# A change to a kernel

A Trainium2 kernel in raw Bass. Each change is traced through the code before it is run; then its result is given, and at the end why.

## The inputs

The reference program's inputs, by name, type and shape:

~~~text
x: float32 [3125, 256]
src: int32 [50000]
dst: int32 [50000]
edge_attr_128: float32 [50000, 128]
edge_attr_16: float32 [50000, 16]
edge_attr_64: float32 [50000, 64]
edge_weight1: float32 [50000, 1]
L0_gnn_W_in2f: float32 [256, 256]
L0_gnn_Wf1: float32 [64, 256]
L0_gnn_bf1: float32 [256]
L0_gnn_Wf2: float32 [256, 256]
L0_gnn_bf2: float32 [256]
L0_gnn_Wo1: float32 [256, 256]
L0_gnn_bo1: float32 [256]
L0_gnn_Wo2: float32 [256, 256]
L0_gnn_bo2: float32 [256]
L0_ffn_router_w: float32 [8, 256]
L0_ffn_w1: float32 [8, 256, 256]
L0_ffn_b1: float32 [8, 256]
L0_ffn_w2: float32 [8, 256, 256]
L0_ffn_b2: float32 [8, 256]
L1_gnn_W_l: float32 [256, 256]
L1_gnn_b_l: float32 [256]
L1_gnn_W_r: float32 [256, 256]
L1_gnn_b_r: float32 [256]
L1_gnn_W_e: float32 [16, 256]
L1_gnn_att: float32 [4, 64]
L1_gnn_W_res: float32 [256, 256]
L1_gnn_bias: float32 [256]
L1_ffn_Wg: float32 [256, 8]
L1_ffn_bg: float32 [8]
L1_ffn_W1: float32 [8, 256, 1024]
L1_ffn_b1: float32 [8, 1024]
L1_ffn_W2: float32 [8, 1024, 256]
L1_ffn_b2: float32 [8, 256]
L2_gnn_W1: float32 [256, 128]
L2_gnn_b1: float32 [128]
L2_gnn_W2: float32 [128, 64]
L2_gnn_b2: float32 [64]
L2_gnn_W3: float32 [64, 128]
L2_gnn_b3: float32 [128]
L2_gnn_W4: float32 [128, 256]
L2_gnn_b4: float32 [256]
L2_ffn_Wr: float32 [256, 8]
L2_ffn_br: float32 [8]
L2_ffn_W1: float32 [8, 256, 256]
L2_ffn_b1: float32 [8, 256]
L2_ffn_g1: float32 [8, 256]
L2_ffn_be1: float32 [8, 256]
L2_ffn_m1: float32 [8, 256]
L2_ffn_v1: float32 [8, 256]
L2_ffn_W2: float32 [8, 256, 256]
L2_ffn_b2: float32 [8, 256]
L2_ffn_g2: float32 [8, 256]
L2_ffn_be2: float32 [8, 256]
L2_ffn_m2: float32 [8, 256]
L2_ffn_v2: float32 [8, 256]
L2_ffn_Wo: float32 [8, 256, 256]
L2_ffn_bo: float32 [8, 256]
L3_gnn_Wn: float32 [256, 256]
L3_gnn_bn: float32 [256]
L3_gnn_We: float32 [256, 128]
L3_gnn_be: float32 [256]
L3_gnn_attn: float32 [1, 1, 256]
L3_ffn_gate_w: float32 [256, 8]
L3_ffn_gate_b: float32 [8]
L3_ffn_w1: float32 [8, 256, 1024]
L3_ffn_b1: float32 [8, 1024]
L3_ffn_w2: float32 [8, 1024, 256]
L3_ffn_b2: float32 [8, 256]
~~~

## The kernel

This version passes the check below. Parts that the changes do not touch are left out, as marked.

~~~python
from contextlib import ExitStack
import numpy as np
import concourse.bass as bass
from concourse import mybir
F32 = mybir.dt.float32
I32 = mybir.dt.int32
BF16 = mybir.dt.bfloat16
FP16 = mybir.dt.float16
U16 = mybir.dt.uint16
ALU = mybir.AluOpType
ACT = mybir.ActivationFunctionType
AX = mybir.AxisListType
P = 128
N = 3125
D = 256
DC = D // P
E = 50000
NT = -(-N // P)
NP = NT * P
TAIL = N - (NT - 1) * P
EC = E // P
EX = E - EC * P
PAIR = 2 * P
BATCH = 4
# ... lines 25 to 29 left out
PAIRS = NB * TWO
# ... lines 31 to 36 left out
SPAN = 512
SPANS = -(-NP // SPAN)
CELLS = NT * SPANS
KEYS = CELLS + 1
ITEMS = PAIRS + NT * (SPANS - 1)
# ... lines 42 to 44 left out
def at(tensor, t, width):
    if isinstance(t, int):
        return tensor[:, t * width:(t + 1) * width]
    return tensor[:, bass.ds(t * width, width)]
class Placement:
    def __init__(self, nc, s, key, other, fields, weighted):
        self.key, self.other, self.fields, self.weighted = key, other, fields, weighted
        self.first = {}
        at_column = 0
        for name, width in fields:
# ... lines 55 to 57 left out
        self.width = at_column + META
        self.pos = self.meta = None
        self.blanked = None
        self.records = nc.dram_tensor(f"records_by_{key}", [SLOTS, self.width], F32, kind="Internal").ap()
# ... lines 62 to 64 left out
    def __init__(self, eng, sem, base=0):
        self.eng, self.sem, self.base, self.n = eng, sem, base, 0
# ... lines 67 to 80 left out
    def sb(self, name, shape, dt=F32):
        return self.ctx.enter_context(self.nc.sbuf_tensor(f"{self.name}_{name}", shape, dt))
    def ps(self, name, shape, dtype=F32):
        return self.ctx.enter_context(self.nc.psum_tensor(f"{self.name}_{name}", shape, dtype))
    def sem(self, name):
        self.sems.append(self.nc.alloc_semaphore(f"{self.name}_{name}"))
        return self.sems[-1]
# ... lines 88 to 93 left out
        self.ident = s.sb("ident", [P, P])
        self.before = s.sb("before", [P, P])
        self.ones = s.sb("ones", [P, P])
        self.zeros = s.sb("zeros", [P, 512])
        self.eps = s.sb("eps", [P, 1])
        self.columns = s.sb("columns", [P, P])
        self.rank8 = s.sb("rank8", [P, NT * EXPERTS])
        self.mean16 = s.sb("mean16", [P, NT * 16])
        self.dinv = s.sb("dinv", [P, NT])
# ... lines 103 to 111 left out
        self.counts = nc.dram_tensor("counts", [(ITEMS + P) * P, SPAN], U16, kind="Internal").ap()
# ... lines 113 to 117 left out
        if width not in self.tables:
            self.tables[width] = self.nc.dram_tensor(f"table{width}", [NP, width], F32, kind="Internal").ap()
        return self.tables[width]
def row(vector):
    return vector.rearrange("(o n) -> o n", o=1)
def column(vector):
    return vector.rearrange("(p o) -> p o", o=1)
def spread(vector):
    return row(vector).to_broadcast([P, vector.shape[0]])
# ... lines 127 to 142 left out
        self.ps = s.ps("turn", [P, 2, 512])
# ... lines 144 to 184 left out
    def turn(self, pe, net, q, k, width=D, tick=None):
# ... lines 186 to 189 left out
        for lo in range(0, width, P):
# ... lines 191 to 193 left out
    def keep(self, act, q, k, rows=P, chunks=DC):
# ... lines 195 to 199 left out
    def project(self, pe, q, k, out, weights, last=True):
# ... lines 201 to 208 left out
        index = s.sb("index", [P, P], I32)
# ... lines 210 to 256 left out
        wide, one = [P, EC + 1], [P, NT]
# ... lines 258 to 266 left out
        t["ps"] = s.ps("ps_sums", [P, 2, 512])
# ... lines 268 to 300 left out
        base, pairs, first = t["base"], t["pairs"], t["first"]
# ... lines 302 to 329 left out
        for lo, hi, p in ((0, EC, P), (EC, EC + 1, EX)):
# ... lines 331 to 345 left out
class CellNumbering:
    COLUMNS = 13
    GROUPS = EC // COLUMNS
    PARTS = 5
    ROWS = EC // PARTS
    OF_PART = ROWS // COLUMNS
    def __init__(self, s, net, shared, to, near, far, weight):
        self.to, self.near, self.far, self.weight, self.t = to, near, far, weight, shared
        assert self.COLUMNS * self.GROUPS == EC and self.OF_PART * self.COLUMNS == self.ROWS <= P and self.OF_PART % 2 == 0
        wide, cells, blocks = [P, EC + 1], [P, CELLS], [P, NT]
# ... lines 356 to 361 left out
        self.before = s.sb("cell_before", [P, P], BF16)
        self.ident = s.sb("cell_ident", [P, P], BF16)
        self.nothing = s.sb("cell_nothing", [P, KEYS], BF16)
# ... lines 365 to 380 left out
        self.ones = s.sb("cell_ones", cells)
# ... lines 382 to 386 left out
        self.first = s.sb("cell_first", blocks)
        self.end = s.sb("cell_end", blocks)
        self.ps = s.ps("cell_ps", [P, 2, 512])
# ... lines 390 to 404 left out
        bank = self.ps if c < 4 else self.t["ps"]
        lo = c % 2 * 256
# ... lines 407 to 426 left out
        for lo, hi, p in ((0, EC, P), (EC, EC + 1, EX)):
# ... lines 428 to 445 left out
        for lo, hi, p in ((0, EC, P), (EC, EC + 1, EX)):
# ... lines 447 to 454 left out
        link(dve.tensor_copy(self.count[:, :], t["ps"][:, 1, 0:CELLS]))
# ... lines 456 to 519 left out
    def tensor(self, pe, net):
# ... lines 521 to 544 left out
        for c in range(self.PARTS + 1):
            rows = self.ROWS if c < self.PARTS else P
# ... lines 547 to 555 left out
        with pe.Fori(0, self.PARTS) as i:
            with pe.Fori(0, self.OF_PART // turns) as u:
                for n in range(turns):
# ... lines 559 to 561 left out
                    for c in range(self.COLUMNS):
                        j = m * self.COLUMNS + c
                        out = self.ps[:, (n * self.COLUMNS + c) % 2, 0:CELLS]
                        own = self.ident[0:self.ROWS, bass.ds(j, 1)].to_broadcast([self.ROWS, P])
# ... lines 566 to 570 left out
class Scatter:
    def __init__(self, s, net, to, columns, ring, chunks, first=0, last=True, placed=None):
        self.to, self.a, self.columns, self.ring, self.chunks = to, net.a, columns, ring, chunks
# ... lines 574 to 578 left out
        self.loaded = [s.sem(f"loaded_{to.key}{b}") for b in range(ring)]
# ... lines 580 to 587 left out
    def load(self, sp, q, i, b):
# ... lines 589 to 591 left out
        for name, w in self.to.fields:
            c = self.to.first[name]
            rows = self.a[name][0:EC * P, :].rearrange("(p j) w -> p (j w)", p=P)
# ... lines 595 to 610 left out
    def load_left(self, sp):
        for b in range(self.ring):
            sp.wait_ge(self.scattered[b], self.chunks // self.ring * 16 * self.columns)
        for n, (j, w_j, p) in enumerate(self.left):
            rec = tiled(self.rec[n][0:p, 0:w_j * self.to.width], self.to.width)
            for name, w in self.to.fields:
                c = self.to.first[name]
                if j < EC:
                    rows = tiled(self.a[name][0:EC * P, :].rearrange("(p j) w -> p (j w)", p=P)[:, j * w:(j + w_j) * w], w)
                else:
                    rows = self.a[name][EC * P:E, :].unsqueeze(1)
# ... lines 622 to 648 left out
def batch_records(records, q, lo, hi):
    rows = records[bass.ds(q * (BATCH * P), BATCH * P), :]
# ... lines 651 to 671 left out
        ps = s.ps("ps", [P, 2, 512])
# ... lines 673 to 761 left out
def mark_nodes(eng, net, onehot, near):
    wide = [P, BATCH, P]
    return eng.tensor_tensor(tiled(onehot[:, :], P), net.columns[:, :].unsqueeze(1).to_broadcast(wide),
                             near.unsqueeze(2).to_broadcast(wide), ALU.is_equal)
class Gather:
    def __init__(self, s, net, placed, table, width, lo):
        self.net, self.placed, self.table, self.width, self.lo, self.n = net, placed, table, width, lo, placed.width - lo
        self.rec = [s.sb(f"rec{b}", [P, BATCH * self.n]) for b in range(RING)]
        self.idx = [s.sb(f"idx{b}", [P, BATCH], I32) for b in range(RING)]
        self.rows = [s.sb(f"rows{b}", [P, BATCH * width]) for b in range(RING)]
# ... lines 772 to 784 left out
    def load(self, sp, more=None):
# ... lines 786 to 801 left out
    def column(self, b, c, k=None):
        c -= self.lo
        if k is None:
            return tiled(self.rec[b][:, :], self.n)[:, :, c]
        return self.rec[b][:, k * self.n + c:k * self.n + c + 1]
# ... lines 807 to 809 left out
    def hot(self, eng, q, i, b, tick=None):
# ... lines 811 to 845 left out
    width = ps.shape[1]
    for lo in range(0, width, 512):
        n = min(512, width - lo)
        ins = pe.matmul(ps[:, lo:lo + n], net.zeros[:, 0:P], net.zeros[:, 0:n], start=opens, stop=not opens)
    return ins
BESIDE = EC // NB * NB
def l0_gnn_edges(net):
    nc, a = net.nc, net.a
    HC = D // P
    WIDE = BATCH * P
# ... lines 856 to 875 left out
        loaded = s.sem("loaded")
# ... lines 877 to 1049 left out
        loaded = s.sem("loaded")
# ... lines 1051 to 1140 left out
GROUP = UN * P
# ... lines 1142 to 1151 left out
        moe_front(net, name, logits, router, xT=xT)
# ... lines 1153 to 1155 left out
def moe_front(net, name, logits, router, keeps_tokens=False, xT=None, xn=None):
    nc, a = net.nc, net.a
    by_expert = router.shape[0] == EXPERTS
    with ExitStack() as ctx:
        s = net.scope(name + "f", ctx)
        f = Front(s)
        rows = s.sb("rows", [EXPERTS, D])
        w = s.sb("w", [P, DC * EXPERTS])
        ps = s.ps("ps", [P, 3, 512])
# ... lines 1165 to 1168 left out
        kept = s.sem("kept")
# ... lines 1170 to 1273 left out
            one = s.sb("one", [P, NT * EXPERTS])
            two = s.sb("two", [P, NT * EXPERTS])
# ... lines 1276 to 1281 left out
            ps = s.ps("ps", [P, 2, 512])
            loaded = s.sem("loaded")
# ... lines 1284 to 1421 left out
def moe_bias(net, name, mix, bias, acc):
    nc = net.nc
    with ExitStack() as ctx:
        s = net.scope(name + "b", ctx)
        rows = s.sb("rows", [EXPERTS, D])
        own = [s.sb(f"own{b}", [P, EXPERTS]) for b in range(UN)]
        ownT = [s.sb(f"ownT{b}", [EXPERTS, P]) for b in range(UN)]
        ps_t = s.ps("ps_t", [EXPERTS, 3, 512])
        ps = s.ps("ps", [P, 3, 512])
        loaded = s.sem("loaded")
        taken = s.sem("taken")
        turned = s.sem("turned")
        kept = s.sem("kept")
# ... lines 1435 to 1476 left out
def moe_experts(net, name, xT, mix, acc, layers, last):
# ... lines 1478 to 1483 left out
    with ExitStack() as ctx:
# ... lines 1485 to 1487 left out
        hT = [s.sb(f"hT{l}", [P, widths[l + 1] * GROUP]) for l in range(len(layers))]
# ... lines 1489 to 1492 left out
        own = [[s.sb(f"own{l}_{v}", [P, widths[l + 1]]) for v in range(min(2, len(vs)))]
# ... lines 1494 to 1573 left out
        def _(act):
# ... lines 1575 to 1580 left out
            with act.Fori(0, EXPERTS // 2) as i:
                for b in range(2):
# ... lines 1583 to 1590 left out
                    with act.Fori(0, NI) as g:
                        q = e * NI + g
                        for l, (_, vs, func) in enumerate(layers):
# ... lines 1594 to 1596 left out
                            for c in range(halves[l]):
                                half, m = divmod(c, widths[l + 1])
                                act.wait_ge(products, q * H + starts[l] + c + 1)
                                act.activation(hT[l][:, m * GROUP + half * PART:m * GROUP + (half + 1) * PART],
                                               ps_h[:, c % 4, 0:PART], func,
                                               bias=own[l][0][:, m:m + 1],
                                               scale=own[l][1][:, m:m + 1] if len(vs) > 1 else 1.0)\
                                    .then_inc(active, 1)
        @block.vector
        def _(dve):
# ... lines 1607 to 1617 left out
            for l, (_, vs, _) in enumerate(layers):
                if len(vs) > 1:
                    bias, gain, shift, mean, var = (t[:, :] for t in vec[l])
# ... lines 1621 to 1635 left out
SLICE = 2 * P
class Counting:
    EACH = 12
    HOTS = 3
    HALF = PAIRS // 2
    def __init__(self, s, net, groups):
        self.net, self.placed, self.groups = net, net.by_src, groups
# ... lines 1643 to 1654 left out
        self.ones = s.sb("ones_bf16", [P, P], BF16)
# ... lines 1656 to 1684 left out
    def prepare_sync(self, sp):
        for h in range(2):
            rows = self.placed.records[h * self.HALF * PAIR:(h + 1) * self.HALF * PAIR, :].rearrange("(t s) r -> t s r", s=PAIR)
            sp.dma_start(self.meta[:, h * PAIR * 2:(h + 1) * PAIR * 2].rearrange("t (s r) -> t s r", r=2),
                         rows[:, :, self.placed.far:self.placed.near + 1]).then_inc(self.meta_loaded, 16)
    def prepare_pool(self, pool):
        pool.iota(self.item_i[:, :], pattern=[[1, self.run]], base=0, channel_multiplier=0).then_inc(self.iotas, 1)
        pool.iota(self.pair_i[:, :], pattern=[[self.HALF, 2]], base=0, channel_multiplier=1).then_inc(self.iotas, 1)
        pool.iota(self.row_i[:, :], pattern=[[1, SPAN]], base=0, channel_multiplier=0).then_inc(self.iotas, 1)
    def prepare_tensor(self, pe, ps):
# ... lines 1695 to 1700 left out
        pe.matmul(ps[:, 6, 0:self.run], self.ones[0:NT, :], at(self.begun, 0, self.run), start=True, stop=True).then_inc(self.counted, 1)
# ... lines 1702 to 1786 left out
    def store(self, act, g, b, u):
        n = g * self.EACH + u
        act.wait_ge(self.total_ready, n + 2)
        act.dma_start(self.net.counts[bass.ds(n * P, P), :], self.total[b * self.EACH + u][:, :]).then_inc(self.total_stored[b], 16)
# ... lines 1791 to 1802 left out
def moe_sparse(net, name, router, bias, kind, choices, groups, w1, b1, func, w2, b2, keeps_tokens=False, counts=False):
# ... lines 1804 to 1808 left out
        moe_front(net, name, logits, router, keeps_tokens, xn=xn)
# ... lines 1810 to 1814 left out
def moe_scatter(net, name, xn, to, counting):
    nc = net.nc
    with ExitStack() as ctx:
# ... lines 1818 to 1820 left out
            ps = s.ps("ps", [P, 7, 512])
# ... lines 1822 to 1833 left out
        def _(pool):
# ... lines 1835 to 1838 left out
            for t in range(NT):
                rows = P if t < NT - 1 else TAIL
# ... lines 1841 to 1845 left out
def moe_groups(net, name, to, w1, b1, func, w2, b2, counting):
    nc, a = net.nc, net.a
    F = a[w1].shape[2]
    FC = F // P
    BANKS = FC // 2
    TILES = SLICE // P
    with ExitStack() as ctx:
# ... lines 1853 to 1855 left out
        rows = [s.sb(f"rows{b}", [P, TILES * D]) for b in range(2)]
        xT = [s.sb(f"xT{b}", [P, DC * SLICE]) for b in range(2)]
        hT = [s.sb(f"hT{b}", [P, FC * SLICE]) for b in range(2)]
# ... lines 1859 to 1867 left out
        loaded = s.sem("loaded")
# ... lines 1869 to 1892 left out
        def _(sp):
            sp.dma_start(b1_rows[:, :], a[b1].rearrange("e (c p) -> (e c) p", p=P)).then_inc(loaded, 16)
            sp.dma_start(b2_all[:, :], spread(a[b2].rearrange("e d -> (e d)"))).then_inc(loaded, 16)
            def load_in(g, i, b):
                e = expert_of(sp, g)
                sp.wait_ge(turned, g + 1)
                sp.dma_start(tiled(rows[b][:, :], D),
                             to.tokens[bass.ds(g * SLICE, SLICE), :].rearrange("(t p) d -> p t d", p=P)).then_inc(rows_loaded[b], 16)
# ... lines 1901 to 1955 left out
        def _(act):
# ... lines 1957 to 1961 left out
            def activate(g, i, b):
                e = expert_of(act, g)
                act.wait_ge(outs, (g + 1) * TILES)
                for n in range(BANKS):
                    act.wait_ge(hidden, (g + 2) * BANKS + n + 1)
                    act.sem_inc(act_tick, 1)
                    for m in (2 * n, 2 * n + 1):
                        ins = act.activation(at(hT[b], m, SLICE), ps_h[:, n, (m % 2) * SLICE:(m % 2 + 1) * SLICE], func,
                                             bias=b1_cols[:, bass.ds(e * FC + m, 1)])
# ... lines 1971 to 2028 left out
def moe_combine(net, name, to):
    nc = net.nc
    LARGEST = float(np.finfo(np.float32).max)
    with ExitStack() as ctx:
        s = net.scope(name + "o", ctx)
        rows = [s.sb(f"rows{c}", [P, NT * D]) for c in range(to.choices)]
# ... lines 2035 to 2040 left out
        def _(pool):
            for t in range(NT):
                for c in range(to.choices):
                    pool.indirect_dma_start(at(rows[c], t, D), None, to.outputs,
                                            bass.IndirectOffsetOnAxis(to.slot_out[c][:, t:t + 1], 0)).then_inc(gathered[t // UN], 16)
# ... lines 2046 to 2092 left out
def edge_means(net):
    nc = net.nc
    placed = net.by_dst
    lo = placed.first["edge_attr_16"]
    W = 17
    firsts = [sum(1 for a, _ in ATTR_PRODUCTS if a < n) for n in range(4)]
    with ExitStack() as ctx:
# ... lines 2100 to 2103 left out
        ident = s.sb("ident_bf16", [P, P], BF16)
# ... lines 2105 to 2109 left out
        ps = s.ps("ps", [P, NT * W])
        ps_t = s.ps("ps_t", [P, RING, 1024], BF16)
        ident_ready = s.sem("ident_ready")
        loaded = [s.sem(f"loaded{b}") for b in range(RING)]
# ... lines 2114 to 2119 left out
        kept = s.sem("kept")
# ... lines 2121 to 2134 left out
        def _(sp):
# ... lines 2136 to 2139 left out
            def keep(q, i, b):
                sp.wait_ge(kept, RING + q + 1)
                sp.dma_start(net.attr_parts[bass.ds(q * P, P), :], partsT[b][:, :]).then_inc(stored[b], 16)
# ... lines 2143 to 2146 left out
        def _(pe):
# ... lines 2148 to 2150 left out
            def add(q, i, b):
# ... lines 2152 to 2157 left out
                pe.wait_ge(kept, q + 1)
# ... lines 2159 to 2165 left out
        def _(act):
            act.sem_inc(kept, RING)
            def first(q, i, b):
                act.wait_ge(loaded[b], i * 16 + 16)
                act.wait_ge(turned, q + 1)
                act.activation(copies(parts[b], 0), repeated(tiled(rec[b][:, :], n)[:, :, 0:16], 0), ACT.Copy).then_inc(first_ready, 1)
            def second(q, i, b):
                act.wait_ge(rest_ready, q + 1)
                act.activation(copies(parts[b], 1), repeated(tiled(rest[b][:, :], 16), 1), ACT.Copy).then_inc(second_ready, 1)
            def keep(q, i, b):
# ... lines 2176 to 2179 left out
                act.activation(partsT[b][:, :], ps_t[:, b, 0:BATCH * P], ACT.Copy).then_inc(kept, 1)
# ... lines 2181 to 2184 left out
        def _(dve):
            link = Chain(dve, chain)
            dve.tensor_copy(ident[:, :], net.ident[:, :]).then_inc(ident_ready, 1)
# ... lines 2188 to 2201 left out
            sums = tiled(ps[:, :], W)
# ... lines 2203 to 2210 left out
def gat_edges(net, name, heads, each, table, lo, logits_of, tops=None):
    nc = net.nc
    KH = BATCH * heads
    W = heads * (each + 1)
# ... lines 2215 to 2217 left out
    with ExitStack() as ctx:
# ... lines 2219 to 2268 left out
        def _(dve):
# ... lines 2270 to 2317 left out
            def add(k):
                def step(q, i, b):
# ... lines 2320 to 2325 left out
                    for h in range(heads):
                        own = slice(h * (each + 1), (h + 1) * (each + 1))
# ... lines 2328 to 2336 left out
        def _(pe):
# ... lines 2338 to 2369 left out
            def spread(q, i, b):
                pe.wait_ge(shrink_ready, q * TWO + TWO)
                for m in range(BATCH):
                    ins = pe.matmul(at(ps_top, m, heads), at(nodehot[b], m, P), top_at(b, m // 2), start=True, stop=True)
                    if m == 0 and (not isinstance(q, int) or q):
                        ins.then_inc(g.hot_free, 1)
                ins.then_inc(spread_top, 1)
# ... lines 2377 to 2380 left out
        def _(act):
# ... lines 2382 to 2387 left out
            def turn(q, i, b):
                act.wait_ge(hot_turned, q + 1)
                act.activation(outside[b][:, :], ps_hot[:, :], ACT.Copy, bias=-HUGE, scale=HUGE)
                act.activation(nodehot[b][:, :], ps_hot[:, :], ACT.Copy).then_inc(nodehot_ready, 1)
# ... lines 2392 to 2394 left out
            def weigh(q, i, b):
# ... lines 2396 to 2399 left out
                for k in range(TWO):
                    act.wait_ge(summed, q * TWO + k + 1)
                    for m in (2 * k, 2 * k + 1):
                        out = by_head(at(weighted, m, W), each + 1)
                        for h in range(heads):
                            lo = m * g.width + h * each
                            act.activation(out[:, h, 0:each], g.rows[b][:, lo:lo + each], ACT.Copy,
                                           scale=power[b][:, m * heads + h:m * heads + h + 1])
                        ins = act.activation(out[:, :, each], at(power[b], m, heads), ACT.Copy)
# ... lines 2409 to 2411 left out
            def flush(q, i, b):
                for k in range(TWO):
# ... lines 2414 to 2418 left out
                    if tops is not None:
                        act.activation(at(tops, blk, heads), top_at(b, k), ACT.Copy).then_inc(flushed, 1)
                    act.activation(at(net.work, blk, W), total[k][:, :], ACT.Copy).then_inc(flushed, 1)
            skewed(act, (3, shrinks), (3, weigh), (0, turn), (4, flush))
class L1Logits:
    SLOPE = 0.2
    def __init__(self, net, xr, att, s, g, ps_x, nodehot, logit, logit_ready, nodehot_ready):
        self.net, self.xr, self.att, self.g = net, xr, att, g
# ... lines 2427 to 2432 left out
        self.loaded = s.sem("we_loaded")
# ... lines 2434 to 2436 left out
        self.sums = s.sem("e_sums")
        self.x_read = s.sem("x_read")
        self.bent = s.sem("bent")
# ... lines 2440 to 2447 left out
    def load_batch(self, sp, q, b):
        sp.dma_start(self.attrT[b][:, :], self.net.attr_parts[bass.ds(q * P, P), :]).then_inc(self.attr_loaded[b], 16)
# ... lines 2450 to 2470 left out
    def tensor(self, pe, q, i, b):
# ... lines 2472 to 2474 left out
        for k in range(TWO):
# ... lines 2476 to 2481 left out
            ins.then_inc(self.sums, 1)
    def vector_steps(self):
        return self.vector_early, self.vector_middle, self.vector_late, self.hot
    def join(self, dve, q, b, k):
        dve.wait_ge(self.sums, q * TWO + k + 1)
        dve.tensor_tensor(self.e[k][:, :], self.ps_x[:, k, 0:2 * D], at(self.g.rows[b], k, 2 * D), ALU.add).then_inc(self.x_read, 1)
    def bend(self, dve, q, k):
        e = self.e[k][:, :]
        dve.wait_ge(self.x_read, q * TWO + TWO + k + 1)
        dve.scalar_tensor_tensor(e, e, self.SLOPE, e, ALU.mult, ALU.max).then_inc(self.bent, 1)
# ... lines 2492 to 2499 left out
    def multiply(self, pool, q):
        for k in range(TWO):
            e = tiled(self.e[k][:, :], D)
            pool.wait_ge(self.bent, q * TWO + k + 1)
# ... lines 2504 to 2525 left out
def l1_nodes(net, xr, res, att, own_logit):
    nc, a = net.nc, net.a
    H, C = 4, 64
    W = H * (C + 1)
    table = net.table(D)
    with ExitStack() as ctx:
# ... lines 2532 to 2534 left out
        bs = {n: s.sb(n, [P, D]) for n in ("b_l", "b_r", "bias")}
# ... lines 2536 to 2540 left out
        ps = s.ps("ps", [P, 3, 2 * 512])
        loaded = s.sem("loaded")
# ... lines 2543 to 2551 left out
        def _(sp):
            for n, w in ws.items():
                sp.dma_start(w[:, :].rearrange("p (c n) -> p c n", c=DC), chunked(a[f"L1_gnn_{n}"])).then_inc(loaded, 16)
            for n, v in bs.items():
                sp.dma_start(v[:, :], spread(a[f"L1_gnn_{n}"])).then_inc(loaded, 16)
            sp.dma_start(att[:, :], spread(a["L1_gnn_att"].rearrange("h c -> (h c)"))).then_inc(loaded, 16)
# ... lines 2558 to 2563 left out
        def _(dve):
# ... lines 2565 to 2575 left out
            def residual(t, i, k):
                dve.tensor_tensor(at(res, t, D), ps[:, THIRD[k], 512:512 + D], bs["bias"][:, :], ALU.add)
# ... lines 2578 to 2596 left out
        def _(pe):
            f.start_tensor(pe)
            pe.wait_ge(loaded, 128)
            def turn(t, i, k):
# ... lines 2601 to 2603 left out
                pe.transpose(f.ps[0:16, k % 2, D:D + P], mean[k][:, :], net.ident[:, :])
                f.turn(pe, net, t, k)
            def project(t, i, k):
                pe.wait_ge(f.xT_ready, UN + t + 1)
                pe.wait_ge(joined, third_free(t))
                for n, (name, w) in enumerate(ws.items()):
# ... lines 2610 to 2613 left out
        def _(act):
            f.start_scalar(act)
            f.root(act, net)
            def keep(t, i, k):
                act.wait_ge(f.turned, UN + t + 1)
                act.wait_ge(f.projected, t + 1)
                act.activation(meanT[k][:, :], f.ps[0:16, k % 2, D:D + P], ACT.Copy)
                f.keep(act, t, k)
            skewed(act, (0, keep), ring=UN, total=NT)
def l1_finish(net, res, own_logit, top):
    nc = net.nc
    H, C = 4, 64
    W = H * (C + 1)
    with ExitStack() as ctx:
# ... lines 2628 to 2654 left out
        def _(dve):
# ... lines 2656 to 2660 left out
            dve.wait_ge(weights_ready, 1)
            link(dve.tensor_tensor(total[:, :], acc[:, :, C], top[:, :], ALU.mult))
            link(dve.tensor_tensor(total[:, :], total[:, :], own_logit[:, :], ALU.add))
            link(dve.reciprocal(total[:, :], total[:, :]))
            link(dve.tensor_tensor(top[:, :], top[:, :], total[:, :], ALU.mult))
            link(dve.tensor_tensor(own_logit[:, :], own_logit[:, :], total[:, :], ALU.mult))
            heads = low[:, :].rearrange("p (n c) -> p n c", c=C)
            link(dve.tensor_tensor(heads, acc[:, :, 0:C], every(top), ALU.mult))
            link(dve.tensor_tensor(v, v, low[:, :], ALU.add))
            dve.wait_ge(xl_loaded, 16)
            link(dve.tensor_tensor(heads, xl[:, :].rearrange("p (n c) -> p n c", c=C), every(own_logit), ALU.mult))
            link(dve.tensor_tensor(v, v, low[:, :], ALU.add))
            link(dve.tensor_scalar(low[:, :], v, 0.0, None, ALU.min))
            dve.sem_inc(to_power, 1)
# ... lines 2675 to 2697 stand in the diff
        loaded = s.sem("loaded")
        diag_ready = s.sem("diag_ready")
# ... lines 2700 to 2706 stand in the diff
        span_summed = s.sem("span_summed")
        span_scaled = s.sem("span_scaled")
        bent = s.sem("bent")
        projected = s.sem("projected")
# ... lines 2711 to 2720 stand in the diff
                    for t in range(NT):
                        n = c * SPANS + g
# ... lines 2723 to 2732 stand in the diff
            else:
# ... lines 2734 to 2743 stand in the diff
                    for t in range(NT):
                        if t % 2 == 0:
                            load_counts(sp, g, t, (c * SPANS + g) * NT + t)
        @block.tensor
        def _(pe):
            for g in range(SPANS):
                for j, t in enumerate(tiles(g)):
                    pe.wait_ge(diag_ready, t + 1)
                    if g >= 4 and j == 0:
                        pe.wait_ge(row_ready, g - 3)
# ... lines 2754 to 2773 stand in the diff
                lhsT = at(hs[c % 2], t, k_in)
                if t == 0 and n >= 2:
                    pe.wait_ge(span_scaled, n - 1)
# ... lines 2777 to 2790 stand in the diff
        def _(dve):
            for t in range(NT):
# ... lines 2793 to 2808 stand in the diff
                    return
                dve.wait_ge(projected, n + 1)
                dve.wait_ge(biased, 1)
                dve.tensor_tensor(net.x[:, 4 * g * D:4 * g * D + len(tiles(g)) * D], net.x[:, 4 * g * D:4 * g * D + len(tiles(g)) * D],
# ... lines 2813 to 2822 stand in the diff
                    take(n - 1)
            def close():
                scale(len(CONVS) * SPANS - 1)
                take(len(CONVS) * SPANS - 1)
            spans_of(visit, close)
        @block.gpsimd
# ... lines 2829 to 2835 stand in the diff
                    for t in range(1, NT, 2):
                        load_counts(pool, g, t, (c * SPANS + g) * NT + t)
        @block.scalar
        def _(act):
            for g in range(SPANS):
# ... lines 2841 to 2856 stand in the diff
                if c == 3:
                    return
# ... lines 2859 to 2873 stand in the diff
                    take(n - 1)
            spans_of(visit, lambda: None)
def gcn_nodes(net, name, out, weights):
    nc, a = net.nc, net.a
    n = a[weights].shape[1]
    with ExitStack() as ctx:
        s = net.scope(name, ctx)
        f = Front(s)
        w = s.sb("w", [P, DC * n])
        ps = s.ps("ps", [P, 3, 512])
        loaded = s.sem("loaded")
        out_done = s.sem("out_done")
        pe_tick = s.sem("pe_tick")
        block = ctx.enter_context(nc.Block())
        @block.sync
        def _(sp):
            sp.dma_start(w[:, :].rearrange("p (c n) -> p c n", c=DC), chunked(a[weights])).then_inc(loaded, 16)
        @block.vector
        def _(dve):
# ... lines 2893 to 2896 left out
            def take_out(t, i, k):
                dve.wait_ge(f.projected, UN + t + 1)
                dve.tensor_scalar(at(out, t, n), ps[:, THIRD[k], 0:n], at(net.dinv, t, 1), None, ALU.mult).then_inc(out_done, 1)
# ... lines 2900 to 2919 left out
def l2_gnn(net):
    hs = [net.work[:, n * NT * P:(n + 1) * NT * P] for n in range(2)]
    gcn_nodes(net, "l2a", hs[0], "L2_gnn_W1")
    gcn_dense(net, hs)
class L3Logits:
    SLOPE = 0.01
    def __init__(self, net, wide, s, g, ps_x, nodehot, logit, logit_ready, nodehot_ready):
        self.net, self.wide, self.g, self.logit, self.logit_ready = net, wide, g, logit, logit_ready
# ... lines 2928 to 2951 left out
    def vector_middle(self, dve, q, i, b):
        self.g.wait_rows(dve, i, b)
        dve.wait_ge(self.step, 2 * q + 1)
        dve.tensor_tensor(self.edge[:, :], self.edge[:, :], tiled(self.g.rows[b][:, :], D + 1)[:, :, D], ALU.add)\
# ... lines 2956 to 2961 left out
    def vector_early(self, dve, q, i, b):
# ... lines 2963 to 2965 left out
        for k in range(BATCH):
            ins = dve.tensor_tensor_reduce(at(self.prod, k, P), self.g.columns(b, k, 0, P), self.wide[:, :], 1.0, 0.0,
                                           ALU.mult, ALU.add, self.edge[:, k:k + 1])
        ins.then_inc(self.step, 1)
def l3_gnn(net):
    with ExitStack() as ctx:
        s = net.scope("l3", ctx)
        wide = s.sb("wide", [P, P])
        l3_nodes(net, wide)
        gat_edges(net, "l3e", 1, D, net.table(D + 1), 0, lambda *args: L3Logits(net, wide, *args))
        l3_finish(net)
def l3_nodes(net, wide):
    nc, a = net.nc, net.a
    W = D + 1
    table = net.table(W)
    with ExitStack() as ctx:
# ... lines 2982 to 2997 left out
        ps = s.ps("ps", [P, 3, 512])
        loaded = s.sem("loaded")
# ... lines 3000 to 3011 left out
        def _(sp):
            sp.dma_start(wn[:, :].rearrange("p (c n) -> p c n", c=DC), chunked(a["L3_gnn_Wn"])).then_inc(loaded, 16)
            sp.dma_start(we[:, :].rearrange("p (c n) -> p c n", c=DC), chunked(a["L3_gnn_We"])).then_inc(loaded, 16)
            for c in range(DC):
                sp.dma_start(be[:, c:c + 1], column(a["L3_gnn_be"][c * P:(c + 1) * P])).then_inc(loaded, 16)
                sp.dma_start(attn_col[:, c:c + 1], column(vector[c * P:(c + 1) * P])).then_inc(loaded, 16)
            sp.dma_start(attn[:, :], spread(vector)).then_inc(loaded, 16)
            sp.dma_start(bn[:, :], spread(a["L3_gnn_bn"])).then_inc(loaded, 16)
# ... lines 3020 to 3024 left out
        def _(dve):
            link = Chain(dve, chain)
            dve.wait_ge(loaded, 128)
            for c in range(DC):
                link(dve.tensor_scalar(at(attn_cols, c, P), net.ones[:, :], attn_col[:, c:c + 1], None, ALU.mult))
# ... lines 3030 to 3033 left out
            link(dve.tensor_copy(wide[:, :], ps_w[:, 1, 0:P]))
# ... lines 3035 to 3039 left out
            def bias(t, i, k):
# ... lines 3041 to 3043 left out
            def attend(t, i, k):
                dve.wait_ge(biased, UN + t + 1)
                dve.sem_inc(dve_tick, 1)
                dve.tensor_copy(h[:, bass.ds(t * W, D)], at(held, k, D))
                dve.tensor_tensor_reduce(at(prod, k, D), at(held, k, D), attn[:, :], 1.0, 0.0,
                                         ALU.mult, ALU.add, dot[:, k:k + 1]).then_inc(dotted, 1)
            def finish(t, i, k):
                dve.wait_ge(dotted, t + 1)
                dve.tensor_scalar(h[:, bass.ds(t * W + D, 1)], dot[:, k:k + 1], const[:, :], None, ALU.add).then_inc(h_ready, 1)
            skewed(dve, (0, lambda t, i, k: f.normalize(dve, net, i, k)), (4, finish), (3, attend), (2, bias), ring=UN, total=NT)
        @block.tensor
        def _(pe):
            f.start_tensor(pe)
            pe.wait_ge(loaded, 128)
            for c in range(DC):
                for m in range(DC):
                    pe.transpose(ps_w[:, 0, c * D + m * P:c * D + (m + 1) * P],
                                 wn[:, m * D + c * P:m * D + (c + 1) * P], net.ident[:, :])
# ... lines 3062 to 3080 left out
def l3_finish(net):
    nc = net.nc
    W = D + 1
# ... lines 3084 to 3100 left out
        net = Net(nc, arrays, ctx)
# ... lines 3102 to 3117 left out
def kernel(**inputs):
# ... lines 3119 to 3122 left out
    for name, value in inputs.items():
        arrays[f"in_{name}"] = np.ascontiguousarray(value)
        aps[name] = nc.dram_tensor(f"in_{name}", value.shape, mybir.dt.from_np(arrays[f"in_{name}"].dtype),
# ... lines 3126 to 3130 left out
~~~

## The check

Each version is built for the chip and then run in the instruction-level simulator with its race detector on. The run must end, and the outputs must be finite and agree with the reference within bounds. A version can fail by a data race, a semaphore race, a deadlock, NaN or inf, wrong values, a read of memory that it has not written, or a refusal by the build. The simulator fills memory that was never written with NaN and refuses most reads of bytes that still belong to an earlier tile.

## Change 1, to the kernel above

~~~diff
--- before.py
+++ after.py
@@ -2675,23 +2675,36 @@
             link(dve.scalar_tensor_tensor(v, v, 0.0, net.x[:, :], ALU.max, ALU.add))
             dve.wait_ge(powered, 1)
             link(dve.scalar_tensor_tensor(net.x[:, :], low[:, :], -1.0, v, ALU.add, ALU.add))
-CONVS = ((128, "L2_gnn_b1", "L2_gnn_W2", 64), (64, "L2_gnn_b2", "L2_gnn_W3", 128),
-         (128, "L2_gnn_b3", None, 128), (128, None, "L2_gnn_W4", D))
+CONVS = ((128, "L2_gnn_b1", "L2_gnn_W2", 64), (64, "L2_gnn_b2", None, 64),
+         (64, None, "L2_gnn_W3", 128), (128, None, "L2_gnn_W4", D))
+KEPT = (0, 1, 6)
 def gcn_dense(net, hs):
     nc, a = net.nc, net.a
-    SLOTS_IN, WIDE = NT, 10
-    STEPS = SPANS * NT
+    WIDE = 10
+    HALF = SPAN // 2
+    passing = [g for g in range(SPANS) if g not in KEPT]
     SCALE, BEND, PROJECT, TAKE = 5, 6, 8, 11
+    def tiles(g):
+        return range(4 * g, min(4 * g + 4, NT))
+    def width(g):
+        return len(tiles(g)) * P
+    def halved(c, g):
+        return CONVS[c][0] == 64 and width(g) == SPAN
+    def column_of(c, g, j):
+        n_out = CONVS[c][3]
+        return j // 2 * 512 + j % 2 * n_out if halved(c, g) else j * n_out
     with ExitStack() as ctx:
         s = net.scope("l2d", ctx)
-        counts = [s.sb(f"counts{b}", [P, SPAN], U16) for b in range(SLOTS_IN)]
+        counts = [s.sb(f"counts{b}", [P, SPAN], U16) for b in range(NT)]
+        kept = {g: s.sb(f"kept{g}", [P, NT * width(g)], U16) for g in KEPT}
         wide = [s.sb(f"wide{b}", [P, SPAN]) for b in range(WIDE)]
         diag = [s.sb(f"diag{b}", [P, P]) for b in range(2)]
         dinv_row = s.sb("dinv_row", [P, SPANS * SPAN])
         scaled = [s.sb(f"scaled{b}", [P, SPAN]) for b in range(2)]
         hT = [s.sb(f"hT{b}", [P, SPAN]) for b in range(2)]
-        w = {n: s.sb(n, [k, a[n].shape[1]]) for n, k in (("L2_gnn_W2", P), ("L2_gnn_W3", 64), ("L2_gnn_W4", P))}
-        bias = {n: s.sb(n, [k, 1]) for n, k in (("L2_gnn_b1", P), ("L2_gnn_b2", 64), ("L2_gnn_b3", P))}
+        w = {n: s.sb(n, [P, a[n].shape[1]]) for n in ("L2_gnn_W2", "L2_gnn_W3", "L2_gnn_W4")}
+        bias = {n: s.sb(n, [P, 1]) for n in ("L2_gnn_b1", "L2_gnn_b2")}
+        third_bias = s.sb("third_bias", [P, 2 * P])
         last_bias = s.sb("last_bias", [P, D])
         ps = s.ps("ps", [P, 2, 512])
         ps_p = s.ps("ps_p", [P, 2, 1024])
@@ -2700,7 +2713,7 @@
         diag_used = s.sem("diag_used")
         row_ready = s.sem("row_ready")
         biased = s.sem("biased")
-        counts_loaded = [s.sem(f"counts_loaded{b}") for b in range(SLOTS_IN)]
+        counts_loaded = [s.sem(f"counts_loaded{b}") for b in range(NT)]
         cast_act = s.sem("cast_act")
         cast_dve = s.sem("cast_dve")
         multiplied = s.sem("multiplied")
@@ -2711,10 +2724,6 @@
         taken = s.sem("taken")
         pe_tick = s.sem("pe_tick")
         block = ctx.enter_context(nc.Block())
-        def tiles(g):
-            return range(4 * g, min(4 * g + 4, NT))
-        def width(g):
-            return len(tiles(g)) * P
         def spans_of(visit, close):
             for c in range(len(CONVS)):
                 for g in range(SPANS):
@@ -2723,10 +2732,24 @@
                         visit(c, g, t, n, n * NT + t)
             close()
         def load_counts(eng, g, t, k):
+            c = k // NT // SPANS
+            if c and g in KEPT:
+                return
             first_row = eng.value_load(net.cell_row[0:1, t * SPANS + g:t * SPANS + g + 1], min_val=0, max_val=P * (ITEMS - 1))
-            if k >= SLOTS_IN:
-                wait_cast(eng, k - SLOTS_IN)
-            eng.dma_start(counts[t][:, 0:width(g)], net.counts[bass.ds(first_row, P), 0:width(g)]).then_inc(counts_loaded[t], 16)
+            before = loads(c, g) - 1
+            if before:
+                eng.wait_ge(counts_loaded[t], 16 * before)
+            order = passing.index(g) + c * len(passing) if g in passing else 0
+            if order:
+                c_last, g_last = divmod(order - 1, len(passing))
+                wait_cast(eng, (c_last * SPANS + passing[g_last]) * NT + t)
+            eng.dma_start(taken_in(g, t), net.counts[bass.ds(first_row, P), 0:width(g)]).then_inc(counts_loaded[t], 16)
+        def taken_in(g, t):
+            return at(kept[g], t, width(g)) if g in KEPT else counts[t][:, 0:width(g)]
+        def loads(c, g):
+            if c == 0:
+                return g + 1
+            return SPANS + (c - 1) * len(passing) + (sum(1 for n in passing if n <= g) if g in passing else 0)
         def wait_cast(eng, k):
             if k % 2 == 0:
                 eng.wait_ge(cast_act, k // 2 + 1)
@@ -2734,10 +2757,12 @@
                 eng.wait_ge(cast_dve, k // 2 + 1)
         @block.sync
         def _(sp):
-            for n, t in list(w.items()):
-                sp.dma_start(t[:, :], a[n]).then_inc(loaded, 16)
-            for n, t in list(bias.items()):
-                sp.dma_start(t[:, :], column(a[n])).then_inc(loaded, 16)
+            for n, t in list(w.items()) + list(bias.items()):
+                rows = a[n] if n in w else column(a[n])
+                for lo in range(0, P, rows.shape[0]):
+                    sp.dma_start(t[lo:lo + rows.shape[0], :], rows).then_inc(loaded, 16)
+            for n in range(2):
+                sp.dma_start(at(third_bias, n, P), spread(a["L2_gnn_b3"])).then_inc(loaded, 16)
             sp.dma_start(last_bias[:, :], spread(a["L2_gnn_b4"])).then_inc(loaded, 16)
             for c in range(len(CONVS)):
                 for g in range(SPANS):
@@ -2754,20 +2779,31 @@
                     ins = pe.matmul(ps_p[:, g % 4 // 2, g % 2 * 512 + j * P:g % 2 * 512 + (j + 1) * P], net.ones[:, :], diag[t % 2][:, :],
                                     start=True, stop=True)
                     ins.then_inc(diag_used, 1)
-            pe.wait_ge(loaded, 112)
+            pe.wait_ge(loaded, 160)
             pe.wait_ge(row_ready, SPANS)
             def project(n):
                 c, g = divmod(n, SPANS)
                 k_in, _, weights, n_out = CONVS[c]
-                pe.wait_ge(bent, n + 1) if c < 3 else pe.wait_ge(span_scaled, n + 1)
+                pe.wait_ge(bent, n + 1) if c < 2 else pe.wait_ge(span_scaled, n + 1)
                 if n >= 2:
                     pe.wait_ge(taken, n - 1)
+                sums = hT[n % 2] if c < 2 else scaled[n % 2]
+                if c == 2:
+                    for h in range(2 if halved(c, g) else 1):
+                        cols = min(len(tiles(g)), 2) * n_out
+                        pe.matmul(ps_p[:, n % 2, h * 512:h * 512 + cols], net.ones[h * 64:h * 64 + 1, :],
+                                  third_bias[h * 64:h * 64 + 1, 0:cols], start=True, stop=False)
                 for j, t in enumerate(tiles(g)):
-                    out = ps_p[:, n % 2, j * n_out:(j + 1) * n_out]
+                    out = ps_p[:, n % 2, column_of(c, g, j):column_of(c, g, j) + n_out]
+                    own = slice(0, k_in)
+                    if halved(c, g):
+                        own = slice(j // 2 * k_in, (j // 2 + 1) * k_in)
+                        j %= 2
                     if weights is None:
-                        ins = pe.transpose(out, at(hT[n % 2], j, P), net.ident[:, :])
+                        ins = pe.transpose(out, sums[own, j * P:(j + 1) * P], net.ident[own, own])
                     else:
-                        ins = pe.matmul(out, at(hT[n % 2] if c < 3 else scaled[n % 2], j, P)[0:k_in, :], w[weights][:, :], start=True, stop=True)
+                        ins = pe.matmul(out, sums[own, j * P:(j + 1) * P], w[weights][own, :], start=c != 2,
+                                        stop=c != 2 or j == 1 or t == tiles(g)[-1])
                 ins.then_inc(projected, 1)
             def multiply(c, g, t, n, k):
                 k_in = CONVS[c][0]
@@ -2777,14 +2813,21 @@
                 if g == 0 and c and t % 4 == 0:
                     pe.wait_ge(taken, (c - 1) * SPANS + t // 4 + 1)
                 wait_cast(pe, k)
-                pe.matmul(ps[0:k_in, n % 2, 0:width(g)], lhsT, wide[k % WIDE][:, 0:width(g)], start=t == 0, stop=False)\
-                    .then_inc(multiplied, 1)
+                if halved(c, g):
+                    pe.matmul(ps[0:k_in, n % 2, 0:HALF], lhsT, wide[k % WIDE][:, 0:HALF], start=t == 0, stop=False)
+                    ins = pe.matmul(ps[k_in:P, n % 2, 0:HALF], lhsT, wide[k % WIDE][:, HALF:SPAN], start=t == 0, stop=False)
+                else:
+                    ins = pe.matmul(ps[0:k_in, n % 2, 0:width(g)], lhsT, wide[k % WIDE][:, 0:width(g)], start=t == 0, stop=False)
+                ins.then_inc(multiplied, 1)
                 if t == PROJECT and n:
                     project(n - 1)
                 if t == NT - 1:
                     for j, own in enumerate(tiles(g)):
-                        ins = pe.matmul(ps[0:k_in, n % 2, j * P:(j + 1) * P], at(hs[c % 2], own, k_in), net.ident[:, :],
-                                        start=False, stop=own == tiles(g)[-1])
+                        lo = 0
+                        if halved(c, g):
+                            lo, j = j // 2 * k_in, j % 2
+                        ins = pe.matmul(ps[lo:lo + k_in, n % 2, j * P:(j + 1) * P], at(hs[c % 2], own, k_in), net.ident[:, :],
+                                        start=False, stop=own == tiles(g)[-1] or halved(c, g) and j == 1)
                     ins.then_inc(span_summed, 1)
             spans_of(multiply, lambda: project(len(CONVS) * SPANS - 1))
         @block.vector
@@ -2793,16 +2836,20 @@
                 if t >= 2:
                     dve.wait_ge(diag_used, t - 1)
                 dve.tensor_scalar(diag[t % 2][:, :], net.ident[:, :], at(net.dinv, t, 1), None, ALU.mult).then_inc(diag_ready, 1)
-            dve.wait_ge(loaded, 112)
+            dve.wait_ge(loaded, 160)
             def scale(n):
                 c, g = divmod(n, SPANS)
                 k_in = CONVS[c][0]
                 dve.wait_ge(span_summed, n + 1)
                 if n >= 2:
                     dve.wait_ge(projected, n - 1)
-                    dve.wait_ge(bent, min(n - 1, 3 * SPANS))
-                dve.tensor_tensor(scaled[n % 2][0:k_in, 0:width(g)], ps[0:k_in, n % 2, 0:width(g)],
-                                  dinv_row[0:k_in, g * SPAN:g * SPAN + width(g)], ALU.mult).then_inc(span_scaled, 1)
+                    dve.wait_ge(bent, min(n - 1, 2 * SPANS))
+                cols = HALF if halved(c, g) else width(g)
+                for h in range(2 if halved(c, g) else 1):
+                    own, first = slice(h * k_in, (h + 1) * k_in), g * SPAN + h * HALF
+                    ins = dve.tensor_tensor(scaled[n % 2][own, 0:cols], ps[own, n % 2, 0:cols],
+                                            dinv_row[own, first:first + cols], ALU.mult)
+                ins.then_inc(span_scaled, 1)
             def take(n):
                 c, g = divmod(n, SPANS)
                 if c < 3:
@@ -2813,10 +2860,10 @@
                                   ps_p[:, n % 2, 0:len(tiles(g)) * D], ALU.add).then_inc(taken, 1)
             def visit(c, g, t, n, k):
                 if k % 2:
-                    dve.wait_ge(counts_loaded[t], 16 * (n + 1))
+                    dve.wait_ge(counts_loaded[t], 16 * loads(c, g))
                     if k >= WIDE:
                         dve.wait_ge(multiplied, k - WIDE + 1)
-                    dve.tensor_copy(wide[k % WIDE][:, 0:width(g)], counts[t][:, 0:width(g)]).then_inc(cast_dve, 1)
+                    dve.tensor_copy(wide[k % WIDE][:, 0:width(g)], taken_in(g, t)).then_inc(cast_dve, 1)
                 if t == SCALE and n:
                     scale(n - 1)
                 if t == TAKE and n:
@@ -2829,7 +2876,7 @@
         def _(pool):
             for c in range(len(CONVS)):
                 if c == 1:
-                    pool.wait_ge(loaded, 112)
+                    pool.wait_ge(loaded, 160)
                     pool.tensor_tensor(tiled(net.x[:, :], D), tiled(net.x[:, :], D),
                                        last_bias[:, :].unsqueeze(1).to_broadcast([P, NT, D]), ALU.add).then_inc(biased, 1)
                 for g in range(SPANS):
@@ -2841,16 +2888,17 @@
                 act.wait_ge(diag_used, tiles(g)[-1] + 1)
                 act.activation(dinv_row[:, g * SPAN:g * SPAN + width(g)], ps_p[:, g % 4 // 2, g % 2 * 512:g % 2 * 512 + width(g)], ACT.Copy)\
                     .then_inc(row_ready, 1)
-            act.wait_ge(loaded, 112)
+            act.wait_ge(loaded, 160)
             def bend(n):
                 c, g = divmod(n, SPANS)
-                if c == 3:
+                if c > 1:
                     return
                 k_in, b = CONVS[c][0], CONVS[c][1]
                 act.wait_ge(span_scaled, n + 1)
                 if n >= 2:
                     act.wait_ge(projected, n - 1)
-                act.activation(hT[n % 2][0:k_in, 0:width(g)], scaled[n % 2][0:k_in, 0:width(g)], ACT.Relu, bias=bias[b][:, :])\
+                rows, cols = (2 * k_in, HALF) if halved(c, g) else (k_in, width(g))
+                act.activation(hT[n % 2][0:rows, 0:cols], scaled[n % 2][0:rows, 0:cols], ACT.Relu, bias=bias[b][0:rows, :])\
                     .then_inc(bent, 1)
             def take(n):
                 c, g = divmod(n, SPANS)
@@ -2859,15 +2907,15 @@
                 n_out = CONVS[c][3]
                 act.wait_ge(projected, n + 1)
                 for j, t in enumerate(tiles(g)):
-                    ins = act.activation(at(hs[(c + 1) % 2], t, n_out), ps_p[:, n % 2, j * n_out:(j + 1) * n_out], ACT.Copy,
-                                         scale=at(net.dinv, t, 1))
+                    ins = act.activation(at(hs[(c + 1) % 2], t, n_out), ps_p[:, n % 2, column_of(c, g, j):column_of(c, g, j) + n_out],
+                                         ACT.Copy if c < 2 else ACT.Relu, scale=at(net.dinv, t, 1))
                 ins.then_inc(taken, 1)
             def visit(c, g, t, n, k):
                 if k % 2 == 0:
-                    act.wait_ge(counts_loaded[t], 16 * (n + 1))
+                    act.wait_ge(counts_loaded[t], 16 * loads(c, g))
                     if k >= WIDE:
                         act.wait_ge(multiplied, k - WIDE + 1)
-                    act.activation(wide[k % WIDE][:, 0:width(g)], counts[t][:, 0:width(g)], ACT.Copy).then_inc(cast_act, 1)
+                    act.activation(wide[k % WIDE][:, 0:width(g)], taken_in(g, t), ACT.Copy).then_inc(cast_act, 1)
                 if t == BEND and n:
                     bend(n - 1)
                 if t == TAKE and n:
~~~

### Trace

1. The hunks in order.
- `CONVS`: conv 1 becomes (64, b2, no weights, 64) and conv 2 becomes (64, no bias, W3, 128). New names are `KEPT = (0, 1, 6)`, `passing` = [2, 3, 4, 5], `halved` and `column_of`. New SBUF tensors are `kept[g]` and `third_bias` [128, 256]; `w` and `bias` grow to 128 partitions.
- `counts_loaded` is sized by NT; `tiles` and `width` move up.
- `load_counts`: skips kept spans for c > 0, adds a wait on `counts_loaded[t]`, changes the `wait_cast` index, and writes `taken_in`.
- SP: 64-row weights and biases load twice, `third_bias` twice.
- PE: `loaded` 160; `project` adds a seed matmul for c == 2 and halved operands in `ps_p`; `multiply` writes two partition halves of `ps`.
- DVE: `loaded` 160, `bent` capped at 2·SPANS, `scale` in two halves, cast waits use `loads`.
- Pool: `loaded` 160.
- ACT: `bend` only for c ≤ 1, `take` with Relu for c == 2, cast waits use `loads`.

2. Sizes. NT = 25, SPANS = 7, width(0..5) = 512, width(6) = 128. `halved` holds for c = 1, 2 and g ≤ 5. `kept` adds 25·(512+512+128)·2 = 57,600 bytes per partition. The rest of the scope is counts 25,600, wide 20,480, diag 1,024, dinv_row 14,336, scaled and hT 8,192, weights 1,792, third_bias 1,024 and last_bias 1,024. The scope totals about 131 KB. `net.x` is 25,600 and `net.work` at least 25·260·4 = 26,000; the printed constants add about 7 KB. That gives roughly 190 KB of about 208 KiB usable. The remaining `Net` allocations are left out, so the total cannot be closed. PSUM stays at 2 + 4 banks.

3. Does `loaded` reach 160? W2 has 128 rows (1 DMA), W3 64 rows (2), W4 (1), b1 (1), b2 (2), third_bias (2), last_bias (1). Ten DMAs give 160, the full total, so no partial count meets the wait.

4. `counts_loaded[t]`. For c = 0 all seven spans load, so loads = g + 1. For c = 1, g = 2..5 give 8..11; c = 2 gives 12..15; c = 3 gives 16..19. Kept spans give 7, 11 and 15 for c = 1, 2, 3, values already reached. Can two DMAs be in flight on one semaphore? The Trainium skill, "DMA: Bandwidth & Descriptors", warns that a later DMA's early completions can fill an earlier count. `eng.wait_ge(counts_loaded[t], 16 * before)` holds each load until the previous one is complete: (0,1) waits 16, (1,2) waits 112, (3,5) waits 288. One engine issues all loads of a given t, so each multiple of 16 is reached by one set of increments.

5. Reuse of `counts[t]`. For (0,2) order = 0, which is the first write. For (0,3) order = 1 and it waits for the cast at k = 2·25 + t. For (1,2) order = 4, divmod(3, 4) = (0, 3), so it waits for the cast of (0,5). For (3,5) order = 15, divmod(14, 4) = (3, 2), the cast of (3,4). Every k still casts once, so `k // 2 + 1` stays valid. `kept[g]` is written once at c = 0 and read only after `16 * loads(c, g)`. All waits point to earlier k, leaving no cycle.

6. `bent`. ACT increments it for n = 0..13, 14 in total. PE waits `n + 1` ≤ 14 for c < 2, and DVE waits min(n − 1, 14). Both are reachable. For c ≥ 2 `scaled[n % 2]` is read by PE, and `dve.wait_ge(projected, n - 1)` protects its overwrite.

7. Halved `multiply`. Two groups share bank `ps[:, n % 2]`, on partitions 0:64 and 64:128, both with `start=t == 0`. Does the second start clear the first group's bits? The Trainium skill, "PSUM — Partial Sum Buffer", states that the clear covers only the quadrants written, so the groups are independent. The two writes are column tiles on disjoint partitions, which may share a bank. The self-loop matmuls map j = 0..3 to (lo, column) = (0,0), (0,128), (64,0), (64,128), matching nodes 0..255 and 256..511. In `scale`, h = 1 reads `dinv_row[64:128, g·512+256 : +256]`, which the ACT copy wrote on all 128 partitions. `ins.then_inc(span_scaled, 1)` sits on the second of two disjoint writes in a strict FIFO queue. `bend` reads [0:128, 0:256] with b2 loaded in both halves.

8. `project` for c = 1. Halved transposes read `hT[0:64]` or `hT[64:128]` with `net.ident[own, own]`, both operands starting on the same partition. Columns are 0, 64, 512, 576, so row tile 0 writes the first bank and row tile 64 the second. Different row tiles stay in different banks. For g = 6 one transpose reads `hT[0:64, 0:128]`, written by `bend` with (64, 128).

9. `project` for c = 2. The seed writes columns h·512 : +256 with `start=True` from partition h·64, and `third_bias` is spread on all partitions. The W3 matmuls land at 0, 128, 512, 640 with `start=False`, inside the seeded columns and from the same row tile as the seed of their bank. `stop` is true at the reduced j == 1 in each bank. For g = 6, cols = 128 and `t == tiles(g)[-1]` stops the group. `pe.wait_ge(taken, n - 1)` precedes the seed, and `projected` rides on the last matmul. Across n the same bank changes row tile only behind that wait.

10. Values. `gcn_nodes` stores hs[0] = dinv·(x W1). Old flow: conv 1 gave relu(·+b2) W3 dinv, and conv 2 gave relu(dinv·sum + b3), transposed, times dinv. New flow: conv 1 takes relu(·+b2) transposed, Copy with dinv, into hs[0] at width 64. Conv 2 aggregates it, scales by dinv, multiplies by W3 and adds b3 through the seed. ACT computes Relu(dinv·(S W3 + b3)), which equals dinv·relu(S W3 + b3) for dinv ≥ 0. Aggregation commutes with W3, so hs[1] at width 128 matches the old input to conv 3. The lines forming `dinv` are left out.

11. `hs` reuse. Take for c = 1 writes hs[0] columns t·64; its readers from c = 0 finished before `projected` reached n + 1. Take for c = 2 overwrites hs[1] at width 128 after conv 1's matmuls, ordered by the same wait. Readers wait on `taken` at (c − 1)·7 + t // 4 + 1, which covers tile t.

12. Weighing. No printed line gives a race, a stuck wait or a wrong value. The open items are the SBUF total of step 2 and the builder's acceptance of the 64-partition tiles and the one-row seed. The riskiest new access is the pair of row tiles writing `ps_p`, closed by `j // 2 * 512` in `column_of`, which puts them in separate banks. The forecast is a pass.

Verdict before the run: it passes the check (chance of passing: 72 in 100).

### Result

The version passed the check. It also gave the right result on a Trainium2 chip.

## Why change 1 passed

A near version failed with a data race:

~~~text
PsumBankConflict: PSUM bank conflict (core 0): PE WRITE(l2d_ps_p) and the earlier PE WRITE(l2d_ps_p) both use PSUM bank 4, partitions 0-31, and nothing orders them: the earlier instruction is PE instruction #11929 and engine PE is only synchronized with PE instructions through #11909. PSUM collision: two Tensor Engine matmuls from different row tiles (stationary operands at SBUF partitions 0 and 64, tiling mode 64x128) write the same PSUM bank quadrant (partitions 0-127 and 0-127) without ordering. The PE array runs different row tiles of one tiling mode concurrently; on trn2 this is NRT error 1004 (PSUM_COLLISION) at 4 or more fp32 columns per matmul and silently wrong sums at 1-2 columns.
[cut]
~~~

From that version to this one (the hunks that bear on the fault; 7 others are left out):

~~~diff
--- before.py
+++ after.py
@@ -2691,4 +2691,7 @@
     def halved(c, g):
         return CONVS[c][0] == 64 and width(g) == SPAN
+    def column_of(c, g, j):
+        n_out = CONVS[c][3]
+        return j // 2 * 512 + j % 2 * n_out if halved(c, g) else j * n_out
     with ExitStack() as ctx:
         s = net.scope("l2d", ctx)
@@ -2785,6 +2789,11 @@
                     pe.wait_ge(taken, n - 1)
                 sums = hT[n % 2] if c < 2 else scaled[n % 2]
+                if c == 2:
+                    for h in range(2 if halved(c, g) else 1):
+                        cols = min(len(tiles(g)), 2) * n_out
+                        pe.matmul(ps_p[:, n % 2, h * 512:h * 512 + cols], net.ones[h * 64:h * 64 + 1, :],
+                                  third_bias[h * 64:h * 64 + 1, 0:cols], start=True, stop=False)
                 for j, t in enumerate(tiles(g)):
-                    out = ps_p[:, n % 2, j * n_out:(j + 1) * n_out]
+                    out = ps_p[:, n % 2, column_of(c, g, j):column_of(c, g, j) + n_out]
                     own = slice(0, k_in)
                     if halved(c, g):
@@ -2900,5 +2908,5 @@
                 act.wait_ge(projected, n + 1)
                 for j, t in enumerate(tiles(g)):
-                    ins = act.activation(at(hs[(c + 1) % 2], t, n_out), ps_p[:, n % 2, j * n_out:(j + 1) * n_out],
+                    ins = act.activation(at(hs[(c + 1) % 2], t, n_out), ps_p[:, n % 2, column_of(c, g, j):column_of(c, g, j) + n_out],
                                          ACT.Copy if c < 2 else ACT.Relu, scale=at(net.dinv, t, 1))
                 ins.then_inc(taken, 1)
~~~

The weakest place is `project` for halved spans, where PE writes `ps_p` from two row tiles: `own` is partitions 0:64 for j = 0, 1 and 64:128 for j = 2, 3. The deciding rule comes from the Trainium skill, "PSUM — Partial Sum Buffer": different row tiles may not write one bank at once, and software must keep them apart. The message states the same rule.

The near version wrote `ps_p[:, n % 2, j * n_out:(j + 1) * n_out]`. For c = 1 that is columns 0, 64, 128, 192, all inside one bank of 512 fp32 columns, with no wait between j = 1 and j = 2. The message names stationary operands at partitions 0 and 64 in 64x128 mode writing one bank, likely the transposes of j = 1 and j = 2 in the first halved span. On trn2 this is error 1004.

Here `j // 2 * 512 + j % 2 * n_out` puts row tile 0 at columns 0 and 64 and row tile 64 at 512 and 576 (0, 128, 512, 640 for c = 2), one bank each. The b3 seed follows suit: `net.ones[h * 64:h * 64 + 1, :]` writes from column `h * 512`, once per bank, so its start clears no partial sum.

The trace in hindsight. The forecast was right. Step 8 decided it by placing the two row tiles in separate banks through `column_of`, and step 12 named those row-tile writes as the riskiest access, closed by that same line. Step 2 rested on left-out `Net` allocations, and step 10 on the left-out lines forming `dinv`. The result settles the SBUF total, the builder's acceptance of 64-partition operands and the one-row seed, and the Relu-with-scale rewrite for the check's inputs; the chip run also gave the right result.

To carry over. When a change splits matmul or transpose operands across start partitions 0 and 64, work out the PSUM bank of every output column, bias seeds included. Writes from different row tiles of one tiling mode to the same quadrant need separate banks, or a wait or an explicit drain between them.
